# A change to a kernel

A Trainium2 kernel in raw Bass. Each change is traced through the code before it is run; then its result is given, and at the end why.

## The inputs

From the reference program:

~~~python
kernel_name = 'mk_decoder_postln_d2_seqx_r8_4f80f4'
~~~

The reference program's inputs, by name, type and shape:

~~~text
x: float32 [4, 256, 128]
ctx_1024: float32 [4, 256, 128]
L0_attn_w_in: float32 [128, 128]
L0_attn_w_x: float32 [128, 96]
L0_attn_w_dt: float32 [64, 128]
L0_attn_b_dt: float32 [128]
L0_attn_A_log: float32 [128, 16]
L0_attn_Dp: float32 [128]
L0_xattn_wq_w: float32 [128, 1024]
L0_xattn_wq_b: float32 [1024]
L0_xattn_wk_w: float32 [128, 1024]
L0_xattn_wk_b: float32 [1024]
L0_xattn_wv_w: float32 [128, 1024]
L0_xattn_wv_b: float32 [1024]
L0_xattn_mk: float32 [1, 128, 1024]
L0_xattn_mv: float32 [1, 128, 1024]
L0_xattn_wo_w: float32 [1024, 128]
L0_xattn_wo_b: float32 [128]
L0_ffn_in_proj_w: float32 [384, 128]
L0_ffn_in_proj_b: float32 [384]
L0_ffn_out_w: float32 [128, 128]
L0_ffn_out_b: float32 [128]
L0_ffn_ln1_g: float32 [128]
L0_ffn_ln1_b: float32 [128]
L0_ffn_router_w: float32 [8, 128]
L0_ffn_router_b: float32 [8]
L0_ffn_w1: float32 [8, 128, 128]
L0_ffn_b1: float32 [8, 128]
L0_ffn_w2: float32 [8, 128, 128]
L0_ffn_b2: float32 [8, 128]
L0_ffn_ln2_g: float32 [128]
L0_ffn_ln2_b: float32 [128]
L1_attn_gamma_in: float32 [128]
L1_attn_Wq: float32 [128, 1024]
L1_attn_Wk: float32 [128, 1024]
L1_attn_Wv: float32 [128, 1024]
L1_attn_gnn_w: float32 [2, 64, 64]
L1_attn_gnn_b: float32 [2, 64]
L1_attn_lin_w: float32 [64, 64]
L1_attn_lin_b: float32 [64]
L1_attn_Wo: float32 [1024, 128]
L1_attn_gamma_out: float32 [128]
L1_xattn_Wq: float32 [128, 128]
L1_xattn_bq: float32 [128]
L1_xattn_Wk: float32 [128, 128]
L1_xattn_bk: float32 [128]
L1_xattn_Wv: float32 [128, 128]
L1_xattn_bv: float32 [128]
L1_xattn_Wo: float32 [128, 128]
L1_xattn_bo: float32 [128]
L1_ffn_w1: float32 [512, 128]
L1_ffn_conv_w: float32 [512, 1, 3]
L1_ffn_conv_b: float32 [512]
L1_ffn_w2: float32 [128, 512]
~~~

## The kernel

This version passes the check below. Parts that the changes do not touch are left out, as marked.

~~~python
from contextlib import ExitStack
import concourse.bass as bass
from concourse import mybir
F32 = mybir.dt.float32
BF16 = mybir.dt.bfloat16
F16 = mybir.dt.float16
U32 = mybir.dt.uint32
ALU = mybir.AluOpType
ACT = mybir.ActivationFunctionType
AX = mybir.AxisListType
ds = bass.ds
P = 128
BATCH, SEQ, D = 4, 256, 128
TOK = BATCH * SEQ
TILES = TOK // P
BANK = 512
EPS = 1e-5
class Tally:
    def __init__(self, engine, sem, before=0):
        self.engine, self.sem, self.n, self.before = engine, sem, 0, before
    def add(self, instruction):
        instruction.then_inc(self.sem, 1)
        self.n += 1
    def settle(self):
        self.engine.wait_ge(self.sem, self.before + self.n)
    def step(self, instruction):
        self.add(instruction)
        self.settle()
class Resources:
    def __init__(self, nc, ctx, sems, tag):
        self.nc, self.ctx, self.sems, self.tag = nc, ctx, sems, tag
    def sb(self, name, shape, dt=F32):
        return self.ctx.enter_context(self.nc.sbuf_tensor(name, shape, dt))
    def sem(self, name):
        self.sems.append(self.nc.alloc_semaphore(name=f"{self.tag}_{name}"))
        return self.sems[-1]
class Weights:
# ... lines 38 to 40 left out
    def sb(self, name, shape):
        return self.ctx.enter_context(self.nc.sbuf_tensor(name, shape, F32))
    def load(self, sp):
        for dst, src in self.pairs:
# ... lines 45 to 55 left out
        self.x, self.xt = r.sb("x_rows", [P, TILES, D]), r.sb("x_cols", [P, TOK])
        self.ct = r.sb("ctx_cols", [P, TOK])
        self.ident, self.ones_row = r.sb("identity", [P, P]), r.sb("ones_row", [1, P])
        self.psum = ctx.enter_context(nc.psum_tensor("banks", [P, 8, BANK], F32))
def halves(ap):
    return ap.rearrange("p (h n) -> p h n", h=2)
def transpose_rows(nc, pe, src, src_ready, ident, banks, done):
    for t in range(TILES):
        if src_ready is not None:
            pe.wait_ge(src_ready[0], src_ready[1](t))
        ins = nc.tensor.transpose(banks[t // 4][:, (t % 4) * P:(t % 4 + 1) * P], src[:, t, :], ident)
        if t % 4 == 3:
            ins.then_inc(done, 1)
class NormBuffers:
    def __init__(self, r, tag):
        self.stats, self.mv = r.sb(f"{tag}_stats", [P, TILES, 6]), r.sb(f"{tag}_mean_var", [P, TILES, 2])
        self.ve, self.sd = r.sb(f"{tag}_var_eps", [P, TILES]), r.sb(f"{tag}_std", [P, TILES])
        self.rstd, self.shift = r.sb(f"{tag}_rstd", [P, TILES]), r.sb(f"{tag}_shift", [P, TILES])
        self.var_ready, self.sd_ready = r.sem(f"{tag}_var_ready"), r.sem(f"{tag}_sd_ready")
        self.scale_ready = r.sem(f"{tag}_scale_ready")
def norm_stats(nc, tally, b, rows):
    for t in range(TILES):
        tally.add(nc.vector.bn_stats(b.stats[:, t, :], rows[:, t, :]))
    tally.settle()
    for t in range(TILES):
        tally.add(nc.vector.bn_aggr(b.mv[:, t, :], b.stats[:, t, :]))
    tally.settle()
    nc.vector.tensor_scalar(b.ve[:], b.mv[:, :, 1], EPS, None, ALU.add).then_inc(b.var_ready, 1)
# ... lines 84 to 104 left out
DT_RANK, STATES = 64, 16
DT_MIN, DT_MAX = 0.001, 0.1
def selective_scan(nc, g, a):
    with ExitStack() as ctx:
        FIRST = 3
# ... lines 110 to 119 left out
        parts = r.sb("row_parts", [96, 1, TOK], BF16)
# ... lines 121 to 138 left out
        rsd = r.sb("ssm_rows", [P, TILES, D])
        nb = NormBuffers(r, "ssm_norm")
        loaded = {k: r.sem(f"loaded_{k}") for k in ("x", "ctx", "w", "small")}
        const_done, xt_psum, xt_ready, ct_psum, ct_ready = (r.sem(n) for n in (
            "const_done", "xt_psum", "xt_ready", "ct_psum", "ct_ready"))
# ... lines 144 to 152 left out
        dve_steps, act_steps, pool_steps, c_taken = (r.sem(n) for n in ("dve_steps", "act_steps", "pool_steps", "c_taken"))
        b_taken, skip_ready, inp_parts_last, soft_begun, dt_begun, inp_last_ready, half_summed = (r.sem(n) for n in (
            "b_taken", "skip_ready", "inp_parts_last", "soft_begun", "dt_begun", "inp_last_ready", "half_summed"))
        bank = [g.psum[:, i, :] for i in range(8)]
        pair = [g.psum[:, 2 * i:2 * i + 2, :] for i in range(4)]
        sums = bank[4:6]
        cols = lambda h: slice(h * BANK, (h + 1) * BANK)
# ... lines 160 to 414 left out
HEADS, DK, MEM = 16, 64, 128
PAIRS = HEADS // 2
KEYS = SEQ + MEM
KT = KEYS // P
QT = SEQ // P
VW = DK + 1
UNITS = 2 * BATCH
class MemoryWeights(Weights):
    def __init__(self, nc, ctx, a):
        super().__init__(nc, ctx, "xattn")
        self.w, self.wo = self.sb("xattn_w", [P, 3, HEADS * DK]), self.sb("wo", [P, PAIRS, D])
        self.bv, self.bo = self.sb("bv_all_rows", [P, HEADS * DK]), self.sb("bo_all_rows", [P, D])
        self.bqk = self.sb("bq_bk_cols", [P, 2, PAIRS])
        self.mk, self.mv = self.sb("mk_rows", [P, HEADS * DK]), self.sb("mv_rows", [P, HEADS, DK])
# ... lines 429 to 436 left out
        half = lambda name, shape: ctx.enter_context(nc.sbuf_tensor(name, shape, F16))
# ... lines 438 to 440 left out
        self.mk_hi, self.max_col = half("mk_cols_hi", [P, PAIRS, P]), [half(f"max_cols{i}", [P, P]) for i in range(2)]
        self.ident_h, self.ones, self.part_64 = (half(n, [P, P]) for n in ("identity_h", "xm_ones", "xm_64th"))
        self.high, self.wqk_lo_ready, self.wv_lo_ready, self.ct_lo_ready = (nc.alloc_semaphore(name=f"xattn_{n}") for n in (
            "high_parts", "wqk_lo_ready", "wv_lo_ready", "ct_lo_ready"))
        self.const_done, self.mk_psum, self.mk_hi_ready = (nc.alloc_semaphore(name=f"xattn_{n}") for n in (
# ... lines 446 to 473 left out
        w, w_hi, wo, bo, bv, mk, mv, bqk = given.w, given.w_hi, given.wo, given.bo, given.bv, given.mk, given.mv, given.bqk
        ct_hi, bv_parts = given.ct_hi, given.bv_parts
        w_lo, ct_lo, mk_hi, max_col = given.w_lo, given.ct_lo, given.mk_hi, given.max_col
        ident_h, ones, part_64 = given.ident_h, given.ones, given.part_64
# ... lines 478 to 490 left out
        rsum = [r.sb(f"x_inv_sums{i}", [P, 2]) for i in range(2)]
        on = [r.sb(f"out_normal{i}", [P, QT, HEADS, DK]) for i in range(2)]
        ont = [r.sb(f"out_cols{i}", [P, PAIRS, P]) for i in range(2)]
        rsd = r.sb("xattn_rows", [P, TILES, D])
        nb = NormBuffers(r, "xattn_norm")
        xt_psum, x_hi_ready, x_lo_ready, mk_lo_ready, x_biased = (r.sem(n) for n in (
            "xt_psum", "x_hi_ready", "x_lo_ready", "mk_lo_ready", "x_biased"))
        wqk_lo_ready, ct_lo_ready = given.wqk_lo_ready, given.ct_lo_ready
        bv_lo_ready, mv_hi_ready, mv_lo_ready, v_ones = (r.sem(n) for n in (
            "bv_lo_ready", "mv_hi_ready", "mv_lo_ready", "v_ones"))
        qk_psum, qk_hi_ready, qk_lo_ready, v_psum, v_hi_ready, v_lo_ready = (r.sem(n) for n in (
            "qk_psum", "qk_hi_ready", "qk_lo_ready", "v_psum", "v_hi_ready", "v_lo_ready"))
        rows_done, max_ready, max_turned, max_row_ready, scored, exp_ready, hi_ready, lo_ready = (r.sem(n) for n in (
            "rows_done", "max_ready", "max_turned", "max_row_ready", "scored", "exp_ready", "hi_ready", "lo_ready"))
        pv_done, rsum_ready, on_ready, on_turned, ont_ready, last_cols, y_psum, y_ready, steps_done = (r.sem(n) for n in (
            "pv_done", "rsum_ready", "on_ready", "on_turned", "ont_ready", "last_cols", "y_psum", "y_ready", "steps_done"))
        bank = [g.psum[:, i, :] for i in range(8)]
        row_banks, o_bank, qk_bank = g.psum[:, 0:2, :], bank[6], bank[7]
# ... lines 509 to 521 left out
        ring = [("x", 0), ("mk", 0)]
# ... lines 523 to 526 left out
        place = {what: s for s, what in enumerate(ring)}
        freed = {"x": (x_lo_ready, lambda i: 2), "mk": (mk_lo_ready, lambda i: 1), "unit": (hi_ready, lambda i: i + 1),
                 "v": (v_lo_ready, lambda i: i + 1), "turn": (ont_ready, lambda i: i + 1), "out": (y_ready, lambda i: i + 1)}
        banks_of = lambda what: g.psum[:, 2 + 2 * (place[what] % 2):4 + 2 * (place[what] % 2), :]
        flat = lambda z: z.rearrange("p h n -> p (h n)")
        block = ctx.enter_context(nc.Block())
        def wait_free(engine, what):
            s = place[what]
            if s >= 2:
                kind, i = ring[s - 2]
                engine.wait_ge(freed[kind][0], freed[kind][1](i))
# ... lines 538 to 549 left out
            def split_low(n):
                pool.wait_ge(hi_ready, n + 1)
                if n >= 3:
                    pool.wait_ge(pv_done, n - 2)
                nc.gpsimd.tensor_tensor(flat(e_lo[n % 3][:]), flat(e[n % 2][:]), flat(e_hi[n % 3][:]), ALU.subtract)\
                    .then_inc(lo_ready, 1)
# ... lines 556 to 665 left out
            def turn_out(t):
                wait_free(pe, ("turn", t))
                pe.wait_ge(on_ready, PAIRS * QT * (t // QT) + PAIRS * QT - QT + 1 + t % QT)
                for c in range(PAIRS):
                    ins = nc.tensor.transpose(banks_of(("turn", t))[:, c // 4, (c % 4) * P:(c % 4 + 1) * P],
                                              on[t // QT % 2][:, t % QT, 2 * c:2 * c + 2, :].rearrange("p h d -> p (h d)"),
                                              g.ident[:])
                    if c % 4 == 3:
                        ins.then_inc(on_turned, 1)
            def output(t):
                wait_free(pe, ("out", t))
                if t < LAST:
                    pe.wait_ge(ont_ready, t + 1)
                for c in range(PAIRS):
                    if t >= LAST and c % 4 == 0:
                        pe.wait_ge((ont_ready, last_cols)[c // 4], t + 1 if c == 0 else t - LAST + 1)
                    ins = nc.tensor.matmul(banks_of(("out", t))[:, 0, 0:D], ont[t % 2][:, c, :], wo[:, c, :],
                                           start=(c == 0), stop=(c == PAIRS - 1))
                ins.then_inc(y_psum, 1)
# ... lines 685 to 721 left out
            def exps(n):
                act.wait_ge(scored, n + 1)
                if n >= 2:
                    act.wait_ge(lo_ready, n - 1)
                if n >= 3:
                    act.wait_ge(pv_done, n - 2)
                nc.scalar.activation(e_hi[n % 3][:], banks_of(("unit", n))[:, :, 0:KEYS], ACT.Exp, scale=DK ** -0.5)
                nc.scalar.activation(e[n % 2][:], banks_of(("unit", n))[:, :, 0:KEYS], ACT.Exp, scale=DK ** -0.5)\
                    .then_inc(hi_ready, 1)
# ... lines 731 to 734 left out
            def copy_turned(t):
                act.wait_ge(on_turned, 2 * t + 2)
                if t >= 2:
                    act.wait_ge(y_psum, t - 1)
                nc.scalar.copy(ont[t % 2][:].rearrange("p (f c) m -> p f (c m)", f=2), banks_of(("turn", t)))\
                    .then_inc(ont_ready, 1)
# ... lines 741 to 775 left out
            def maxima(n):
                dve.wait_ge(rows_done, n + 1)
                if n >= 1:
                    dve.wait_ge(max_turned, n)
                nc.vector.tensor_reduce(max_col[n % 2][:].rearrange("p (h n) -> p h n", h=2)[:, :, 0],
                                        row_banks[:, :, 0:KEYS], AX.X, ALU.max, negate=True).then_inc(max_ready, 1)
# ... lines 782 to 799 left out
                nc.vector.tensor_copy(ont[t % 2][:, 4:8, :].rearrange("p c m -> p (c m)"), banks_of(("turn", t))[:, 1, :])\
# ... lines 801 to 807 left out
            def residual(t):
                dve.wait_ge(y_psum, t + 1)
                if t == 0:
                    dve.wait_ge(x_biased, 1)
                nc.vector.tensor_tensor(rsd[:, t, :], banks_of(("out", t))[:, 0, 0:D], g.x[:, t, :], ALU.add).then_inc(y_ready, 1)
                dve.wait_ge(y_ready, t + 1)
                steps.step(nc.vector.bn_stats(nb.stats[:, t, :], rsd[:, t, :]))
                steps.add(nc.vector.bn_aggr(nb.mv[:, t, :], nb.stats[:, t, :]))
# ... lines 816 to 848 left out
EXPERTS = 8
# ... lines 850 to 886 left out
        rsd = r.sb("ffn_rows", [P, TILES, D])
# ... lines 888 to 894 left out
        place = r.sb("best_places", [P, TILES, 8], U32)
# ... lines 896 to 902 left out
        nb = NormBuffers(r, "ffn_norm")
        x_biased, const_done, xt_psum, xt_ready, qkv_psum, qkv_ready = (r.sem(n) for n in (
            "x_biased", "const_done", "xt_psum", "xt_ready", "qkv_psum", "qkv_ready"))
        sub_ready, exp_ready, mixed_ready, mixed_psum, ont_ready, y_psum = (r.sem(n) for n in (
            "sub_ready", "exp_ready", "mixed_ready", "mixed_psum", "ont_ready", "y_psum"))
# ... lines 908 to 1155 left out
GHEADS, GK = 16, 64
GPAIRS = GHEADS // 2
# ... lines 1158 to 1183 left out
def graph_attention(nc, g, a):
    with ExitStack() as ctx:
# ... lines 1186 to 1189 left out
        GT = 2 * QT
        GU = 2 * GPAIRS
        HALF = GHEADS // 2
# ... lines 1193 to 1251 left out
        V_BANK = (6, 2, 3, 7, 4, 5, 6, 7)
# ... lines 1253 to 1331 left out
        def _(pe):
# ... lines 1333 to 1462 left out
            def propagate_feats(ch, t, i):
                b, s = t // 2, t % 2
                for half in range(2):
                    ring = i + half
                    fill_ring(ch, ring)
                    for hh in range(HALF):
                        head = HALF * half + hh
# ... lines 1470 to 1472 left out
            def chunk(ch):
# ... lines 1474 to 1490 left out
                def turn_out(k, t):
                    pe.wait_ge(on_ready, GU * ch + GPAIRS * (t // 2 + 1))
                    turn_wide(ch, k, on, t)
# ... lines 1494 to 1567 left out
        def _(act):
# ... lines 1569 to 1583 left out
            def values_high(ch, n):
                t, half = v_group(n)
                act.wait_ge(v_psum, 8 * ch + n + 1)
                nc.scalar.copy(v_hi[:, t, half_heads(half), 0:GK], heads(bank[V_BANK[n]])).then_inc(v_hi_ready, 1)
            def exps(n):
                act.wait_ge(max_ready, n + 1)
                if n >= 2:
                    act.wait_ge(turned, n - 1)
                    act.wait_ge(prod_ready, n - 1)
                for h in range(2):
                    for s, lo, hi in ((0, 0, 2 * P), (1, 2 * P, CK)):
                        ins = nc.scalar.activation(e[n % 2][:, h, lo:hi], bank[2 * (n % 2) + h][:, lo:hi], ACT.Exp,
                                                   bias=negmax[n % 2][:, s, h:h + 1])
                ins.then_inc(exp_ready, 1)
            def split_high(n):
                act.wait_ge(turned, n + 1)
                nc.scalar.copy(et_hi[:, n % GU], two_banks[2][:, :, 0:CK]).then_inc(et_hi_ready, 1)
            def copy_out(n):
                act.wait_ge(pv_done, n + 1)
                if n >= 3:
                    act.wait_ge(on_ready, n - 2)
                nc.scalar.copy(o_raw[n % 3][:].rearrange("p s h w -> p (s h w)"), bank[6][:, 0:4 * GW])\
                    .then_inc(o_ready, 1)
# ... lines 1607 to 1673 left out
        def _(dve):
# ... lines 1675 to 1693 left out
            def copy_values(ch, n):
                t, half = v_group(n)
# ... lines 1696 to 1698 left out
                nc.vector.tensor_copy(v[:, t, half_heads(half), :], heads(bank[V_BANK[n]])).then_inc(v_ready, 1)
            def maxima(n):
                dve.wait_ge(scored, n + 1)
                sb = two_banks[n % 2]
                nc.vector.tensor_reduce(negmax[n % 2][:, 0, :], sb[:, :, 0:2 * P], AX.X, ALU.max, negate=True)
                nc.vector.tensor_reduce(negmax[n % 2][:, 1, :], sb[:, :, 2 * P:CK], AX.X, ALU.max, negate=True)\
                    .then_inc(max_ready, 1)
            def split_low(n):
                dve.wait_ge(et_hi_ready, n + 1)
                nc.vector.tensor_tensor(et_lo[:, n % GU], two_banks[2][:, :, 0:CK], et_hi[:, n % GU], ALU.subtract)\
                    .then_inc(et_lo_ready, 1)
            def sum_diagonal(n):
                b, c = (n % GU) // GPAIRS, n % GPAIRS
                dve.wait_ge(prod_ready, n + 1)
                nc.vector.tensor_reduce(diag[:, 2 * b:2 * b + 2, 2 * c:2 * c + 2].rearrange("p s h -> p h s"),
                                        prod[n % 2][:], AX.X, ALU.add).then_inc(diag_ready, 1)
            def inverse_sums(n):
                b, c = (n % GU) // GPAIRS, n % GPAIRS
                dve.wait_ge(o_ready, n + 1)
                nc.vector.reciprocal(rsum[:, 2 * b:2 * b + 2, 2 * c:2 * c + 2], o_raw[n % 3][:, :, :, GK])\
                    .then_inc(rsum_ready, 1)
# ... lines 1720 to 1724 left out
            def take_feats(ch, t, i):
                for half in range(2):
                    ring, some = i + half, half_heads(half)
                    dve.wait_ge(filled, 24 * ch + ring + 1)
# ... lines 1729 to 1747 left out
            def chunk(ch):
# ... lines 1749 to 1767 left out
                dve.wait_ge(diag_ready, first + GU)
                dve.wait_ge(rsum_ready, first + GU)
# ... lines 1770 to 1813 left out
                nc.vector.tensor_tensor(y[:, GT * ch:GT * ch + GT, :], bank[7].rearrange("p (t c) -> p t c", c=D),
                                        const_rows[:].unsqueeze(1).broadcast_to([P, GT, D]), ALU.add)\
                    .then_inc(y_ready, 1)
# ... lines 1817 to 1822 left out
            dve.wait_ge(y_ready, 2)
            norm_stats(nc, ends, nb, y)
            norm_scale(nc, dve, ends, nb, 2)
            norm_apply(nc, ends, nb, y, xh)
            ends.step(nc.vector.tensor_tensor(xh[:], xh[:], gamma_out[:].unsqueeze(1).broadcast_to([P, TILES, D]),
                                              ALU.mult))
            ends.step(nc.vector.tensor_tensor(xh[:], xh[:], g.x[:], ALU.add))
            norm_stats(nc, ends, nb, xh)
            norm_scale(nc, dve, ends, nb, 3)
            norm_apply(nc, ends, nb, xh, g.x, VECTOR_TILES)
NHEADS, NK = 16, 8
NW = NK + 1
class NarrowWeights(Weights):
    def __init__(self, nc, ctx, a):
        super().__init__(nc, ctx, "narrow")
        self.w, self.bqk = self.sb("n_w", [P, 4, D]), self.sb("n_bqk", [P, 2])
        self.bv, self.bo = self.sb("n_bv", [P, D]), self.sb("n_bo", [P, D])
        self.pairs = [(self.w[:, j, :], a[f"L1_xattn_W{name}"]) for j, name in enumerate("qkvo")] + [
            (self.bqk[:, 0:1], a["L1_xattn_bq"]), (self.bqk[:, 1:2], a["L1_xattn_bk"]),
            (self.bv[:], every_row(a["L1_xattn_bv"])), (self.bo[:], every_row(a["L1_xattn_bo"])),
        ]
def narrow_attention(nc, g, a):
    with ExitStack() as ctx:
# ... lines 1846 to 2094 stand in the diff
CHUNKS = HID // P
MAGIC = 1.5 * 2 ** 23
LEAST = 1e-5
class QuantisedWeights(Weights):
    def __init__(self, nc, ctx, a):
        super().__init__(nc, ctx, "qffn")
        self.w1, self.w2 = self.sb("w1_cols", [P, HID]), self.sb("w2_cols", [P, HID])
        self.taps, self.cb = self.sb("taps", [P, CHUNKS, 3]), self.sb("conv_bias", [P, CHUNKS])
        self.pairs = [
            (self.w1[:], a["L1_ffn_w1"]), (self.w2[:].rearrange("p (c n) -> p c n", c=CHUNKS), a["L1_ffn_w2"]),
            (self.taps[:], a["L1_ffn_conv_w"]), (self.cb[:], a["L1_ffn_conv_b"]),
        ]
def quantised_ffn(nc, g, a):
    with ExitStack() as ctx:
        r = Resources(nc, ctx, g.sems, "qffn")
        given = g.quantised
# ... lines 2111 to 2119 left out
        scale = r.sb("row_scale", [P, TILES])
        back = r.sb("row_back", [P, TILES])
        xq = r.sb("x_quant", [P, TILES, D])
        xqt = r.sb("x_quant_cols", [P, TOK])
        conv = [r.sb(f"conv{i}", [P, TOK]) for i in range(2)]
        act_cols = r.sb("silu_cols", [P, CHUNKS, TOK])
# ... lines 2126 to 2131 left out
        rsd = r.sb("f_rows", [P, TILES, D])
# ... lines 2133 to 2135 left out
        xt_psum, xt_ready, h_psum, mid_ready, conv_ready, silu_ready = (r.sem(n) for n in (
            "xt_psum", "xt_ready", "h_psum", "mid_ready", "conv_ready", "silu_ready"))
        g_psum, rounded_ready, hq_ready, hq_psum, hqt_ready, y_psum = (r.sem(n) for n in (
            "g_psum", "rounded_ready", "hq_ready", "hq_psum", "hqt_ready", "y_psum"))
        dve_steps, pool_steps = (r.sem(n) for n in (
            "dve_steps", "pool_steps"))
        bank = [g.psum[:, i, :] for i in range(8)]
        pair = [g.psum[:, 2 * i:2 * i + 2, :] for i in range(4)]
        block = ctx.enter_context(nc.Block())
        @block.gpsimd
        def _(pool):
# ... lines 2147 to 2149 left out
            nc.gpsimd.affine_select(out=ident_b[:], in_=ident_b[:], compare_op=ALU.not_equal, fill=1.0, base=0,
                                    pattern=[[-1, P]], channel_multiplier=1).then_inc(const_done, 1)
        @block.tensor
        def _(pe):
# ... lines 2154 to 2159 left out
            pe.wait_ge(xt_ready, 2)
# ... lines 2161 to 2176 left out
            for grp in range(2):
                pe.wait_ge(hq_ready, grp + 1)
                for t in range(4):
                    for c in range(CHUNKS):
                        dst = bank[2 * grp + t // 2].bitcast(BF16)[:, (t % 2) * HID + c * P:(t % 2) * HID + (c + 1) * P]
# ... lines 2182 to 2184 left out
            for t in range(TILES):
# ... lines 2186 to 2190 left out
                if t % 4 == 3:
                    ins.then_inc(y_psum, 1)
        @block.scalar
        def _(act):
            act.wait_ge(xt_psum, 1)
            nc.scalar.copy(xqt[:, 0:BANK], bank[4]).then_inc(xt_ready, 1)
            given.wait(act)
            for c in range(CHUNKS):
# ... lines 2199 to 2201 left out
                nc.scalar.activation(halves(conv[c % 2][:]), pair[c % 2], ACT.Identity, scale=taps[:, c, 1:2],
                                     bias=cb[:, c:c + 1]).then_inc(mid_ready, 1)
# ... lines 2204 to 2215 left out
        def _(dve):
# ... lines 2217 to 2257 left out
            for grp in range(2):
                cols = slice(4 * grp, 4 * grp + 4)
# ... lines 2260 to 2339 left out
~~~

## The check

Each version is built for the chip and then run in the instruction-level simulator with its race detector on. The run must end, and the outputs must be finite and agree with the reference within bounds. A version can fail by a data race, a semaphore race, a deadlock, NaN or inf, wrong values, a read of memory that it has not written, or a refusal by the build. The simulator fills memory that was never written with NaN and refuses most reads of bytes that still belong to an earlier tile. The race detector takes semaphore waits and drains, with what follows from them, as order. Queue order serves between TensorE's matmuls and transposes, except in the row-tile case below; on another engine it does not order a compute instruction's write after an earlier compute instruction's read, whatever the distance. It also counts as data races, when nothing orders them, two engines on one PSUM bank and 32-partition quadrant, reads included; two matmuls from different row tiles of one tiling mode into one bank and quadrant; and two Pool instructions in which different Q7 cores both read or both write the same 16 partitions, the cores being counted from each operand's start partition. A wait on an engine's compute instruction covers its earlier compute instructions. Most reads of SBUF or PSUM bytes last written under another tensor's name are refused, padding included.

## Change 1, to the kernel above

~~~diff
--- before.py
+++ after.py
@@ -1846,249 +1846,292 @@
         r = Resources(nc, ctx, g.sems, "narrow")
         given = g.narrow
         w, bqk, bv, bo = given.w, given.bqk, given.bv, given.bo
-        sel = r.sb("head_rows", [P, NHEADS])
-        q, k = r.sb("nq_cols", [P, TOK]), r.sb("nk_cols", [P, TOK])
-        q_parts = [r.sb(f"nq_part{i}", [P, TOK], F16) for i in range(2)]
-        k_parts = [r.sb(f"nk_part{i}", [P, TOK], F16) for i in range(2)]
-        qm = [[r.sb(f"nq_head{i}_part{j}", [P, TOK], F16) for j in range(2)] for i in range(2)]
-        v = r.sb("n_value_rows", [P, TILES, NHEADS, NK])
-        v_both = r.sb("n_values_parts", [P, TILES, NHEADS, 2, NW], F16)
-        v_flat = v_both[:].rearrange("p t h y w -> p (t h y w)")
-        v_parts = [v_both[:, :, :, y, :] for y in range(2)]
-        e = [r.sb(f"n_probs{i}", [P, QT, SEQ]) for i in range(2)]
-        et = [[r.sb(f"n_probs_cols{i}_part{j}", [P, QT, SEQ], F16) for j in range(2)] for i in range(2)]
-        negmax = [r.sb(f"n_negmax{i}", [P, QT]) for i in range(4)]
-        o_both = r.sb("n_out_raw", [P, TILES, NHEADS, 2, NW])
-        o_heads = o_both[:].rearrange("p t h y w -> p t (h y w)")
-        o = r.sb("n_out_sum", [P, TILES * NHEADS, NW])
-        rsum = r.sb("n_rsum", [P, TILES, NHEADS])
+        GROUPS, GH = NHEADS // 4, 4
+        QUADS, STEPS = BATCH * GROUPS, 2 * BATCH * GROUPS
+        TERMS = 3 * NK
+        saved = nc.dram_tensor("narrow_parts", [2, 2, 2, P, BANK], F16, kind="Internal").ap()
+        parts = [[r.sb(f"n{name}_parts{half}", [P, 2, BANK], F16) for half in range(2)] for name in "qk"]
+        op = [[r.sb(f"n{name}_terms{half}", [P, GROUPS, BANK], F16) for half in range(2)] for name in "qk"]
+        v = r.sb("n_values", [P, TILES * NHEADS * NW + 32])
+        v_heads = v[:, 0:TILES * NHEADS * NW].rearrange("p (t h w) -> p t h w", t=TILES, w=NW)
+        e = [r.sb(f"n_probs{i}", [P, 2, QT, SEQ]) for i in range(4)]
+        max_col = [r.sb(f"n_max_cols{i}", [P, 2, QT]) for i in range(2)]
+        diag = [r.sb(f"n_max_diag{i}", [P, 2, QT, P], F16) for i in range(3)]
+        ident_h, ones_h = r.sb("n_identity_h", [P, P], F16), r.sb("n_ones_h", [P, P], F16)
+        oc = [r.sb(f"n_out_turned{i}", [P, SEQ]) for i in range(2)]
+        rsum = [r.sb(f"n_rsum{i}", [P, QT, GH]) for i in range(2)]
         on = r.sb("n_out", [P, TILES, D])
         ont = r.sb("n_out_cols", [P, TILES, P])
         rsd = r.sb("n_rows", [P, TILES, D])
         nb = NormBuffers(r, "narrow_norm")
-        x_biased, sel_ready, xt_psum, xt_ready, q_psum, q_ready = (r.sem(n) for n in (
-            "x_biased", "sel_ready", "xt_psum", "xt_ready", "q_psum", "q_ready"))
-        k_ready, v_psum, v_ready, v_ones, qm_ready, scored = (r.sem(n) for n in (
-            "k_ready", "v_psum", "v_ready", "v_ones", "qm_ready", "scored"))
-        max_ready, exp_ready, turned, et_hi_ready, et_lo_ready, pv_done = (r.sem(n) for n in (
-            "max_ready", "exp_ready", "turned", "et_hi_ready", "et_lo_ready", "pv_done"))
-        o_ready, on_ready, on_turned, ont_ready, y_psum, dve_steps = (r.sem(n) for n in (
-            "o_ready", "on_ready", "on_turned", "ont_ready", "y_psum", "dve_steps"))
-        pool_steps, q_hi_ready, k_hi_ready, v_hi_ready, lo_ready = (r.sem(n) for n in (
-            "pool_steps", "q_hi_ready", "k_hi_ready", "v_hi_ready", "lo_ready"))
-        PARTS = ((0, 0), (1, 0), (0, 1))
+        x_biased, consts_ready, v_ones, xt_psum = (r.sem(n) for n in ("x_biased", "consts_ready", "v_ones", "xt_psum"))
+        xt_ready = [r.sem(f"xt_ready{half}") for half in range(2)]
+        q_psum, k_psum, v_psum, q_hi_ready, k_hi_ready, v_ready = (r.sem(n) for n in (
+            "q_psum", "k_psum", "v_psum", "q_hi_ready", "k_hi_ready", "v_ready"))
+        parts_ready = [r.sem(f"{name}_parts_ready") for name in "qk"]
+        parts_saved = [[r.sem(f"{name}_parts_saved{half}") for half in range(2)] for name in "qk"]
+        terms_ready = [r.sem(f"terms_ready{half}") for half in range(2)]
+        rows_done, max_ready, diag_ready, scored, exp_ready, pv_done = (r.sem(n) for n in (
+            "rows_done", "max_ready", "diag_ready", "scored", "exp_ready", "pv_done"))
+        oc_ready, oc_turned, rsum_ready, on_ready, on_turned, ont_ready = (r.sem(n) for n in (
+            "oc_ready", "oc_turned", "rsum_ready", "on_ready", "on_turned", "ont_ready"))
+        y_psum, y_ready, dve_steps = (r.sem(n) for n in ("y_psum", "y_ready", "dve_steps"))
         bank = [g.psum[:, i, :] for i in range(8)]
-        pair = [g.psum[:, 2 * i:2 * i + 2, :] for i in range(4)]
-        score_bank = [bank[0], bank[1], bank[4], bank[5]]
-        HUNITS = 2 * BATCH
+        rows_pair, q_pair, k_pair, v_pair = (g.psum[:, i:i + 2, :] for i in (0, 2, 4, 6))
+        score_pair = [q_pair, k_pair]
+        o_bank, turn_bank = bank[6], bank[7]
+        place = lambda n: (n // 2 // GROUPS, n // 2 % GROUPS, n % 2)
+        half_of = lambda b: b // 2
+        tokens = lambda b: slice(b % 2 * SEQ, b % 2 * SEQ + SEQ)
+        head_rows = lambda hp, h: slice(32 * (2 * hp + h), 32 * (2 * hp + h) + TERMS)
+        turn_after = {2 * GROUPS * b + 2 * GROUPS + 3: b for b in range(BATCH)}
+        output_after = {2 * GROUPS * b + 2 * GROUPS + 5: b for b in range(BATCH)}
+        END = max(output_after) + 1
+        ring = []
+        for n in range(END):
+            if n % 2 == 0 and 0 <= (n - 4) // 2 < QUADS:
+                ring.append(("quad", (n - 4) // 2))
+            if n in turn_after:
+                ring.append(("turn", turn_after[n]))
+            if n in output_after:
+                ring.append(("out", output_after[n]))
+        freed = {"quad": (on_ready, lambda i: i + 1), "turn": (ont_ready, lambda i: i + 1),
+                 "out": (y_ready, lambda i: QT * (i + 1))}
         block = ctx.enter_context(nc.Block())
+        def wait_free(engine, what):
+            at = ring.index(what)
+            if at >= 1:
+                kind, i = ring[at - 1]
+                engine.wait_ge(freed[kind][0], freed[kind][1](i))
         @block.sync
         def _(sp):
+            for half in range(2):
+                for j in range(2):
+                    sp.wait_ge(parts_ready[j], half + 1)
+                    sp.dma_start(saved[j, half].rearrange("y p n -> p y n"), parts[j][half][:])\
+                        .then_inc(parts_saved[j][half], 16)
+                for j in range(2):
+                    sp.wait_ge(parts_saved[j][half], 16)
+                    for t in range(3):
+                        y = int(t == 1 + j)
+                        for i in range(GH):
+                            sp.dma_start(op[j][half][32 * i + t * NK:32 * i + (t + 1) * NK, :, :],
+                                         saved[j, half, y].rearrange("(g i d) n -> i d g n", g=GROUPS, d=NK)[i])\
+                                .then_inc(terms_ready[half], 16)
             g.quantised.load(sp)
         @block.gpsimd
         def _(pool):
-            steps = Tally(pool, pool_steps)
-            nc.gpsimd.memset(v_parts[0][:, :, :, NK], 1.0).then_inc(v_ones, 1)
-            nc.gpsimd.memset(v_parts[1][:, :, :, NK], 0.0).then_inc(v_ones, 1)
-            steps.step(nc.gpsimd.memset(sel[:], 1.0))
-            steps.step(nc.gpsimd.affine_select(out=sel[:], in_=sel[:], compare_op=ALU.is_ge, fill=0.0, base=0,
-                                               pattern=[[-NK, NHEADS]], channel_multiplier=1))
-            nc.gpsimd.affine_select(out=sel[:], in_=sel[:], compare_op=ALU.is_ge, fill=0.0, base=NK - 1,
-                                    pattern=[[NK, NHEADS]], channel_multiplier=-1).then_inc(sel_ready, 1)
-            pool.wait_ge(v_hi_ready, 1)
-            nc.gpsimd.tensor_tensor(v_parts[1][:, :, :, 0:NK], v[:], v_parts[0][:, :, :, 0:NK], ALU.subtract)\
-                .then_inc(lo_ready, 1)
-            pool.wait_ge(lo_ready, 3)
-            pool.wait_ge(sel_ready, 1)
-            def mask_queries(head, i):
-                for part in range(2):
-                    nc.gpsimd.tensor_tensor(qm[i][part][:], q_parts[part][:],
-                                            sel[:, ds(head, 1)].broadcast_to([P, TOK]), ALU.mult).then_inc(qm_ready, 1)
-            mask_queries(0, 0)
-            mask_queries(1, 1)
+            nc.gpsimd.memset(v_heads[:, :, :, NK], 1.0).then_inc(v_ones, 1)
+            nc.gpsimd.memset(v[:, TILES * NHEADS * NW:], 0.0).then_inc(v_ones, 1)
+            nc.gpsimd.memset(ones_h[:], 1.0).then_inc(consts_ready, 1)
+            nc.gpsimd.tensor_copy(ident_h[:], g.ident[:]).then_inc(consts_ready, 1)
             given.wait(pool)
             pool.wait_ge(xt_psum, 2)
             add_bias(nc, g.x, bo).then_inc(x_biased, 1)
-            with pool.Fori(0, NHEADS // 2 - 1) as p:
-                for h in range(2):
-                    pool.wait_ge(scored, HUNITS * p + BATCH * (h + 1))
-                    mask_queries(2 * p + 2 + h, h)
+            pool.wait_ge(consts_ready, 2)
+            def spread_maxima(n):
+                pool.wait_ge(max_ready, n + 1)
+                if n >= 3:
+                    pool.wait_ge(scored, n - 2)
+                flat = lambda z: z.rearrange("p h q n -> p (h q) n")
+                nc.gpsimd.tensor_tensor(flat(diag[n % 3][:]), ident_h[:].unsqueeze(1).broadcast_to([P, 2 * QT, P]),
+                                        max_col[n % 2][:].rearrange("p h q -> p (h q)").unsqueeze(2)
+                                        .broadcast_to([P, 2 * QT, P]), ALU.mult).then_inc(diag_ready, 1)
+            for n in range(STEPS):
+                spread_maxima(n)
         @block.tensor
         def _(pe):
             transpose_rows(nc, pe, g.x, None, g.ident[:], bank[0:2], xt_psum)
             given.wait(pe)
-            for j in range(2):
-                nc.tensor.matmul(bank[4 + j], w[:, 1, :], g.ct[:, j * BANK:(j + 1) * BANK], start=True, stop=True)
+            for half in range(2):
+                cols = slice(half * BANK, (half + 1) * BANK)
+                pe.wait_ge(xt_ready[half], 1)
+                nc.tensor.matmul(q_pair[:, half, :], w[:, 0, :], g.xt[:, cols], start=True, stop=True).then_inc(q_psum, 1)
+                nc.tensor.matmul(k_pair[:, half, :], w[:, 1, :], g.ct[:, cols], start=True, stop=True).then_inc(k_psum, 1)
             for t in range(TILES):
-                ins = nc.tensor.matmul(bank[6 + t // 4][:, (t % 4) * D:(t % 4 + 1) * D], g.ct[:, t * P:(t + 1) * P],
+                ins = nc.tensor.matmul(v_pair[:, t // 4, (t % 4) * D:(t % 4 + 1) * D], g.ct[:, t * P:(t + 1) * P],
                                        w[:, 2, :], start=True, stop=True)
             ins.then_inc(v_psum, 1)
-            pe.wait_ge(xt_ready, 2)
-            for j in range(2):
-                ins = nc.tensor.matmul(bank[2 + j], w[:, 0, :], g.xt[:, j * BANK:(j + 1) * BANK], start=True, stop=True)
-            ins.then_inc(q_psum, 1)
-            pe.wait_ge(v_ready, 1)
-            pe.wait_ge(v_ones, 2)
-            pe.wait_ge(lo_ready, 3)
-            def scores(b, h, i):
+            def row_scores(n):
+                b, c, hp = place(n)
+                if n >= 1:
+                    pe.wait_ge(max_ready, n)
+                if n in (0, STEPS // 2):
+                    pe.wait_ge(terms_ready[half_of(b)], 16 * 2 * 3 * GH)
+                queries, keys, at = op[0][half_of(b)], op[1][half_of(b)], tokens(b)
                 for qt in range(QT):
-                    at = b * SEQ + qt * P
-                    for n, (x, y) in enumerate(PARTS):
-                        ins = nc.tensor.matmul(score_bank[i][:, qt * SEQ:(qt + 1) * SEQ], qm[h][x][:, at:at + P],
-                                               k_parts[y][:, b * SEQ:(b + 1) * SEQ], start=(n == 0), stop=(n == 2))
+                    for h in range(2):
+                        part = head_rows(hp, h)
+                        ins = nc.tensor.matmul(rows_pair[:, h, qt * SEQ:(qt + 1) * SEQ],
+                                               queries[part, c, at.start + qt * P:at.start + (qt + 1) * P],
+                                               keys[part, c, at], start=True, stop=True)
+                ins.then_inc(rows_done, 1)
+            def scores(n):
+                b, c, hp = place(n)
+                if n == 0:
+                    pe.wait_ge(parts_ready[0], 2)
+                if n == 1:
+                    pe.wait_ge(parts_ready[1], 2)
+                if n >= 2:
+                    pe.wait_ge(exp_ready, n - 1)
+                dst, at = score_pair[n % 2], tokens(b)
+                queries, keys = op[0][half_of(b)], op[1][half_of(b)]
+                for kt in range(2):
+                    for h in range(2):
+                        part = head_rows(hp, h)
+                        nc.tensor.matmul(dst[:, h, kt * SEQ:(kt + 1) * SEQ],
+                                         keys[part, c, at.start + kt * P:at.start + (kt + 1) * P], queries[part, c, at],
+                                         start=(kt == 0), stop=False, skip_group_check=True)
+                pe.wait_ge(diag_ready, n + 1)
+                for h in range(2):
+                    for kt in range(2):
+                        ins = nc.tensor.matmul(dst[:, h, kt * SEQ:(kt + 1) * SEQ], ones_h[:],
+                                               diag[n % 3][:, h, :, :].rearrange("p q n -> p (q n)"),
+                                               start=False, stop=True, skip_group_check=True)
                 ins.then_inc(scored, 1)
-            def turn(u, i):
-                pe.wait_ge(exp_ready, u + 1)
+            def values(u):
+                b, c = u // GROUPS, u % GROUPS
+                pe.wait_ge(exp_ready, 2 * u + 2)
+                if u == 0:
+                    pe.wait_ge(v_ready, 2)
+                    pe.wait_ge(v_ones, 2)
+                else:
+                    pe.wait_ge(oc_ready, u)
+                for kt in range(2):
+                    for j in range(GH):
+                        head = ((2 * b + kt) * NHEADS + GH * c + j) * NW
+                        ins = nc.tensor.matmul(o_bank[32 * j:32 * (j + 1), 0:SEQ], v[:, head:head + 32],
+                                               e[(2 * u + j // 2) % 4][:, j % 2, kt, :], start=(kt == 0), stop=(kt == 1))
+                ins.then_inc(pv_done, 1)
+            def turn_quad(u):
+                wait_free(pe, ("quad", u))
+                if u == 0:
+                    pe.wait_ge(v_ready, 2)
+                pe.wait_ge(oc_ready, u + 1)
                 for qt in range(QT):
-                    for kt in range(2):
-                        ins = nc.tensor.transpose(bank[2 + i][:, (2 * qt + kt) * P:(2 * qt + kt + 1) * P],
-                                                  e[i][:, qt, kt * P:(kt + 1) * P], g.ident[:])
-                ins.then_inc(turned, 1)
-            def values(u, p, b, h, i):
-                pe.wait_ge(et_lo_ready, u + 1)
-                for qt in range(QT):
-                    for kt in range(2):
-                        head = ds(((QT * b + kt) * NHEADS + h) * 2 * NW + p * (4 * NW), 2 * NW)
-                        for x in range(2):
-                            ins = nc.tensor.matmul(bank[6 + i][:, qt * 2 * NW:(qt + 1) * 2 * NW],
-                                                   et[i][x][:, qt, kt * P:(kt + 1) * P], v_flat[:, head],
-                                                   start=(kt == 0 and x == 0), stop=(kt == 1 and x == 1))
-                ins.then_inc(pv_done, 1)
-            def pair_steps(p, first, more):
-                for j in range(HUNITS):
-                    u, n = HUNITS * p + j, (j + 1) % HUNITS
-                    h, b = n // BATCH, n % BATCH
-                    if j + 1 < HUNITS or more:
-                        if b == 0:
-                            pe.wait_ge(qm_ready, 4 * (p if n else p + 1) + 2 * h + 2)
-                        scores(b, h, n % 4)
-                    if not (first and j < 1):
-                        turn(u - 1, (j - 1) % 2)
-                    if not (first and j < 2):
-                        jj = (j - 2) % HUNITS
-                        values(u - 2, p if j >= 2 else p - 1, jj % BATCH, jj // BATCH, j % 2)
-            pe.wait_ge(qm_ready, 2)
-            scores(0, 0, 0)
-            pair_steps(0, True, True)
-            with pe.Fori(1, NHEADS // 2 - 1) as p:
-                pair_steps(p, False, True)
-            pair_steps(NHEADS // 2 - 1, False, False)
-            last = NHEADS // 2 * HUNITS
-            turn(last - 1, 1)
-            values(last - 2, NHEADS // 2 - 1, BATCH - 2, 1, 0)
-            values(last - 1, NHEADS // 2 - 1, BATCH - 1, 1, 1)
-            pe.wait_ge(on_ready, 1)
-            transpose_rows(nc, pe, on, None, g.ident[:], bank[2:4], on_turned)
-            pe.wait_ge(ont_ready, 2)
-            for t in range(TILES):
-                y = bank[t // 4][:, (t % 4) * D:(t % 4 + 1) * D]
-                ins = nc.tensor.matmul(y, ont[:, t, :], w[:, 3, :], start=True, stop=True)
-            ins.then_inc(y_psum, 1)
+                    ins = nc.tensor.transpose(turn_bank[:, qt * P:(qt + 1) * P], oc[u % 2][:, qt * P:(qt + 1) * P], g.ident[:])
+                ins.then_inc(oc_turned, 1)
+            def turn_out(b):
+                wait_free(pe, ("turn", b))
+                pe.wait_ge(on_ready, GROUPS * (b + 1))
+                for i in range(QT):
+                    ins = nc.tensor.transpose(turn_bank[:, i * P:(i + 1) * P], on[:, QT * b + i, :], g.ident[:])
+                ins.then_inc(on_turned, 1)
+            def output(b):
+                wait_free(pe, ("out", b))
+                pe.wait_ge(ont_ready, b + 1)
+                for i in range(QT):
+                    ins = nc.tensor.matmul(turn_bank[:, i * D:(i + 1) * D], ont[:, QT * b + i, :], w[:, 3, :],
+                                           start=True, stop=True)
+                ins.then_inc(y_psum, 1)
+            row_scores(0)
+            row_scores(1)
+            for n in range(END):
+                if n + 2 < STEPS:
+                    row_scores(n + 2)
+                if n < STEPS:
+                    scores(n)
+                if n % 2 == 1 and 0 <= (n - 3) // 2 < QUADS:
+                    values((n - 3) // 2)
+                if n % 2 == 0 and 0 <= (n - 4) // 2 < QUADS:
+                    turn_quad((n - 4) // 2)
+                if n in turn_after:
+                    turn_out(turn_after[n])
+                if n in output_after:
+                    output(output_after[n])
         @block.scalar
         def _(act):
             act.wait_ge(xt_psum, 1)
-            nc.scalar.copy(g.xt[:, 0:BANK], bank[0]).then_inc(xt_ready, 1)
+            nc.scalar.copy(g.xt[:, 0:BANK], bank[0]).then_inc(xt_ready[0], 1)
             given.wait(act)
-            act.wait_ge(v_psum, 1)
-            nc.scalar.activation(halves(k[:]), pair[2], ACT.Identity, bias=bqk[:, 1:2]).then_inc(k_ready, 1)
-            nc.scalar.activation(halves(k_parts[0][:]), pair[2], ACT.Identity, bias=bqk[:, 1:2]).then_inc(k_hi_ready, 1)
-            act.wait_ge(v_ready, 1)
-            nc.scalar.copy(v_parts[0][:, :, :, 0:NK], v[:]).then_inc(v_hi_ready, 1)
-            act.wait_ge(q_ready, 1)
-            nc.scalar.copy(q_parts[0][:], q[:]).then_inc(q_hi_ready, 1)
-            def exps(u, i, k, first):
-                act.wait_ge(max_ready, u + 1)
-                if not first:
-                    act.wait_ge(turned, u - 1)
-                for qt in range(QT):
-                    ins = nc.scalar.activation(e[i][:, qt, :], score_bank[k][:, qt * SEQ:(qt + 1) * SEQ], ACT.Exp,
-                                               bias=negmax[k][:, qt:qt + 1])
-                ins.then_inc(exp_ready, 1)
-            def split_high(u, i, first):
-                act.wait_ge(turned, u + 1)
-                if not first:
-                    act.wait_ge(pv_done, u - 1)
-                nc.scalar.copy(et[i][0][:].rearrange("p q n -> p (q n)"), bank[2 + i]).then_inc(et_hi_ready, 1)
-            def pair_steps(p, first):
-                for j in range(HUNITS):
-                    u = HUNITS * p + j
-                    exps(u, j % 2, j % 4, first and j < 2)
-                    if not (first and j < 1):
-                        split_high(u - 1, (j - 1) % 2, first and j < 3)
-            pair_steps(0, True)
-            with act.Fori(1, NHEADS // 2) as p:
-                pair_steps(p, False)
-            split_high(NHEADS // 2 * HUNITS - 1, 1, False)
-            act.wait_ge(on_turned, 1)
-            nc.scalar.copy(ont[:, 0:4, :].rearrange("p t c -> p (t c)"), bank[2]).then_inc(ont_ready, 1)
+            for half in range(2):
+                act.wait_ge(q_psum, half + 1)
+                nc.scalar.activation(parts[0][half][:, 0, :], q_pair[:, half, :], ACT.Identity, bias=bqk[:, 0:1])\
+                    .then_inc(q_hi_ready, 1)
+                act.wait_ge(k_psum, half + 1)
+                nc.scalar.activation(parts[1][half][:, 0, :], k_pair[:, half, :], ACT.Identity, bias=bqk[:, 1:2])\
+                    .then_inc(k_hi_ready, 1)
+            def exps(n):
+                act.wait_ge(scored, n + 1)
+                if n >= 4:
+                    act.wait_ge(pv_done, (n - 4) // 2 + 1)
+                nc.scalar.activation(e[n % 4][:].rearrange("p h k n -> p h (k n)"), score_pair[n % 2], ACT.Exp,
+                                     scale=NK ** -0.5).then_inc(exp_ready, 1)
+            def copy_quad(u):
+                act.wait_ge(pv_done, u + 1)
+                if u >= 2:
+                    act.wait_ge(oc_turned, u - 1)
+                nc.scalar.copy(oc[u % 2][:], o_bank[:, 0:SEQ]).then_inc(oc_ready, 1)
+            for n in range(2 * QUADS + 3):
+                if n < STEPS:
+                    exps(n)
+                if n % 2 == 1 and n >= 3:
+                    copy_quad((n - 3) // 2)
             norm_finish(nc, act, nb, 1, rsd, g.x)
         @block.vector
         def _(dve):
             steps = Tally(dve, dve_steps)
             dve.wait_ge(xt_psum, 2)
-            nc.vector.tensor_copy(g.xt[:, BANK:], bank[1]).then_inc(xt_ready, 1)
+            nc.vector.tensor_copy(g.xt[:, BANK:], bank[1]).then_inc(xt_ready[1], 1)
             given.wait(dve)
+            for half in range(2):
+                dve.wait_ge(q_hi_ready, half + 1)
+                nc.vector.scalar_tensor_tensor(parts[0][half][:, 1, :], q_pair[:, half, :], bqk[:, 0:1],
+                                               parts[0][half][:, 0, :], ALU.add, ALU.subtract).then_inc(parts_ready[0], 1)
+                dve.wait_ge(k_hi_ready, half + 1)
+                nc.vector.scalar_tensor_tensor(parts[1][half][:, 1, :], k_pair[:, half, :], bqk[:, 1:2],
+                                               parts[1][half][:, 0, :], ALU.add, ALU.subtract).then_inc(parts_ready[1], 1)
             dve.wait_ge(v_psum, 1)
-            for t in range(TILES):
-                ins = nc.vector.tensor_tensor(v[:, t].rearrange("p h d -> p (h d)"),
-                                              bank[6 + t // 4][:, (t % 4) * D:(t % 4 + 1) * D], bv[:], ALU.add)
-            ins.then_inc(v_ready, 1)
-            dve.wait_ge(q_psum, 1)
-            nc.vector.tensor_scalar(halves(q[:]), pair[1], bqk[:, 0:1], NK ** -0.5, ALU.add, ALU.mult)\
-                .then_inc(q_ready, 1)
-            dve.wait_ge(k_ready, 1)
-            dve.wait_ge(k_hi_ready, 1)
-            nc.vector.tensor_tensor(k_parts[1][:], k[:], k_parts[0][:], ALU.subtract).then_inc(lo_ready, 1)
-            dve.wait_ge(q_ready, 1)
-            dve.wait_ge(q_hi_ready, 1)
-            nc.vector.tensor_tensor(q_parts[1][:], q[:], q_parts[0][:], ALU.subtract).then_inc(lo_ready, 1)
-            def maxima(u, i):
-                dve.wait_ge(scored, u + 1)
-                nc.vector.tensor_reduce(negmax[i][:], score_bank[i].rearrange("p (q n) -> p q n", q=QT), AX.X, ALU.max,
+            for half in range(2):
+                nc.vector.tensor_tensor(v_heads[:, 4 * half:4 * half + 4, :, 0:NK],
+                                        v_pair[:, half, :].rearrange("p (t h d) -> p t h d", t=4, d=NK),
+                                        bv[:].rearrange("p (h d) -> p h d", d=NK).unsqueeze(1)
+                                        .broadcast_to([P, 4, NHEADS, NK]), ALU.add).then_inc(v_ready, 1)
+            def maxima(n):
+                dve.wait_ge(rows_done, n + 1)
+                if n >= 2:
+                    dve.wait_ge(diag_ready, n - 1)
+                nc.vector.tensor_reduce(max_col[n % 2][:], rows_pair.rearrange("p h (q n) -> p h q n", q=QT), AX.X, ALU.max,
                                         negate=True).then_inc(max_ready, 1)
-            def split_low(u, i):
-                dve.wait_ge(et_hi_ready, u + 1)
-                nc.vector.tensor_tensor(et[i][1][:].rearrange("p q n -> p (q n)"), bank[2 + i],
-                                        et[i][0][:].rearrange("p q n -> p (q n)"), ALU.subtract)\
-                    .then_inc(et_lo_ready, 1)
-            def copy_out(u, p, b, h, i):
-                dve.wait_ge(pv_done, u + 1)
-                nc.vector.tensor_copy(o_heads[:, QT * b:QT * b + QT, ds(h * 2 * NW + p * (4 * NW), 2 * NW)],
-                                      bank[6 + i][:, 0:QT * 2 * NW].rearrange("p (q w) -> p q w", q=QT))\
-                    .then_inc(o_ready, 1)
-            def pair_steps(p, first, more):
-                for j in range(HUNITS):
-                    u, n = HUNITS * p + j, (j + 1) % HUNITS
-                    if j + 1 < HUNITS or more:
-                        maxima(u + 1, n % 4)
-                    if not (first and j < 1):
-                        split_low(u - 1, (j - 1) % 2)
-                    if not (first and j < 2):
-                        jj = (j - 2) % HUNITS
-                        copy_out(u - 2, p if j >= 2 else p - 1, jj % BATCH, jj // BATCH, j % 2)
-            maxima(0, 0)
-            pair_steps(0, True, True)
-            with dve.Fori(1, NHEADS // 2 - 1) as p:
-                pair_steps(p, False, True)
-            pair_steps(NHEADS // 2 - 1, False, False)
-            last = NHEADS // 2 * HUNITS
-            split_low(last - 1, 1)
-            copy_out(last - 2, NHEADS // 2 - 1, BATCH - 2, 1, 0)
-            copy_out(last - 1, NHEADS // 2 - 1, BATCH - 1, 1, 1)
-            dve.wait_ge(o_ready, last)
-            both = o_both[:].rearrange("p t h y w -> p (t h) y w")
-            steps.step(nc.vector.tensor_tensor(o[:], both[:, :, 0, :], both[:, :, 1, :], ALU.add))
-            steps.step(nc.vector.reciprocal(rsum[:].rearrange("p t h -> p (t h)"), o[:, :, NK]))
-            nc.vector.tensor_tensor(on[:].rearrange("p t (h d) -> p (t h) d", d=NK), o[:, :, 0:NK],
-                                    rsum[:].rearrange("p t h -> p (t h)").unsqueeze(2)
-                                    .broadcast_to([P, TILES * NHEADS, NK]), ALU.mult).then_inc(on_ready, 1)
-            dve.wait_ge(on_turned, 2)
-            nc.vector.tensor_copy(ont[:, 4:8, :].rearrange("p t c -> p (t c)"), bank[3]).then_inc(ont_ready, 1)
-            dve.wait_ge(y_psum, 1)
-            dve.wait_ge(x_biased, 1)
-            eights = lambda z: z.rearrange("p (h t) c -> p h (t c)", h=2)
-            steps.step(nc.vector.tensor_tensor(eights(rsd[:]), eights(g.x[:]), pair[0], ALU.add))
-            norm_stats(nc, steps, nb, rsd)
+            def normalise(u):
+                b, c = u // GROUPS, u % GROUPS
+                dve.wait_ge(oc_turned, u + 1)
+                o = turn_bank[:, 0:QT * P].rearrange("p (q j w) -> p q j w", q=QT, j=GH)
+                nc.vector.reciprocal(rsum[u % 2][:], o[:, :, :, NK]).then_inc(rsum_ready, 1)
+                dve.wait_ge(rsum_ready, u + 1)
+                nc.vector.tensor_tensor(on[:, QT * b:QT * b + QT, c * 32:(c + 1) * 32].rearrange("p q (j d) -> p q j d", j=GH),
+                                        o[:, :, :, 0:NK], rsum[u % 2][:].unsqueeze(3).broadcast_to([P, QT, GH, NK]),
+                                        ALU.mult).then_inc(on_ready, 1)
+            def copy_turned(b):
+                dve.wait_ge(on_turned, b + 1)
+                nc.vector.tensor_copy(ont[:, QT * b:QT * b + QT, :].rearrange("p t n -> p (t n)"), turn_bank[:, 0:QT * P])\
+                    .then_inc(ont_ready, 1)
+            def residual(b):
+                dve.wait_ge(y_psum, b + 1)
+                if b == 0:
+                    dve.wait_ge(x_biased, 1)
+                for t in range(QT * b, QT * b + QT):
+                    nc.vector.tensor_tensor(rsd[:, t, :], turn_bank[:, t % QT * D:(t % QT + 1) * D], g.x[:, t, :], ALU.add)\
+                        .then_inc(y_ready, 1)
+                for t in range(QT * b, QT * b + QT):
+                    dve.wait_ge(y_ready, t + 1)
+                    steps.add(nc.vector.bn_stats(nb.stats[:, t, :], rsd[:, t, :]))
+                steps.settle()
+                for t in range(QT * b, QT * b + QT):
+                    steps.add(nc.vector.bn_aggr(nb.mv[:, t, :], nb.stats[:, t, :]))
+            maxima(0)
+            maxima(1)
+            for n in range(END):
+                if n + 2 < STEPS:
+                    maxima(n + 2)
+                if n % 2 == 0 and 0 <= (n - 4) // 2 < QUADS:
+                    normalise((n - 4) // 2)
+                if n in turn_after:
+                    copy_turned(turn_after[n])
+                if n in output_after:
+                    residual(output_after[n])
+            steps.settle()
+            nc.vector.tensor_scalar(nb.ve[:], nb.mv[:, :, 1], EPS, None, ALU.add).then_inc(nb.var_ready, 1)
             norm_scale(nc, dve, steps, nb, 1)
             norm_apply(nc, steps, nb, rsd, g.x, VECTOR_TILES)
 HID = 512
~~~

### Trace

1. Hunks in order.
 - Buffers: the head mask, `q`, `k`, `qm`, `et` and `o_both` go. Added are a DRAM tensor `saved`, fp16 `parts` and `op`, a padded fp32 `v`, four `e`, two `max_col`, three `diag`, `ident_h`, `ones_h`, two `oc` and two `rsum`.
 - Semaphores: new per-half and per-stage ones.
 - PSUM: banks 0-1 hold row scores, 2-3 and 4-5 scores, 6 the value product, 7 a turn ring.
 - SP: `parts` go to DRAM and return to `op`, then `g.quantised.load(sp)`.
 - Pool: constants, the bias, 32 `spread_maxima`.
 - PE: projections, `row_scores`, `scores`, `values`, `turn_quad`, `turn_out`, `output`.
 - ACT: high parts, `exps`, `copy_quad`. DVE: low parts, values, maxima, normalise, residual, statistics per batch.

2. Space. New per-partition bytes: parts 8192, op 16384, v 4736, e 16384, diag 3072, constants 512, oc 2048, three row buffers 12288, about 64 KB. Old: q/k 8192, parts 8192, qm 8192, v 4096, v_both 4608, e and et 8192, o_both 9216, o 4608, rows 12288, about 67.6 KB. The section shrinks.

3. DMA round trip. Each `parts[j][half]` is [128,2,512] and the destination view is the same. SP waits `parts_ready[j] >= half+1`, incremented by DVE's low part, which itself waited for ACT's high part. The read back waits for the full 16 on a semaphore of its own. `saved[j,half,y]` as `(g i d) n`, taken at i, is [8,4,512] and fits `op[32i+8t : +8, :, :]`. Count: 2·3·4 = 24 DMAs, 384, and PE waits `16 * 2 * 3 * GH` = 384, the complete total. The Trainium skill (DMA page) warns that shared semaphores mislead at intermediate values; only the total is used here. Closed.

4. Terms. For q, y is (0,1,0); for k it is (0,0,1). Products: hi·hi, lo·hi, hi·lo. Rows 24-31 of each strip are never written; are they read? `head_rows` stops at +24. Closed. Head of group c, strip j is 4c+j, and `values` uses `GH * c + j` with `e[(2u + j//2) % 4][:, j % 2]`, where n = 2u+hp. Consistent.

5. Projections. PE waits `xt_ready[0]`, then `[1]`, so the ACT read of bank 0 and the DVE read of bank 1 are over before `row_scores(0)`. DVE reads bank 2 after `q_hi_ready >= 1`, while ACT is on bank 4 and then 3. DVE reads bank 4 after `k_hi_ready`. No bank is shared at one time. `scores(0)` overwrites banks 2-3 after `parts_ready[0] >= 2`, `scores(1)` banks 4-5 after `parts_ready[1] >= 2`; both cover the ACT reads too. Each vector instruction has one PSUM tensor input, which is legal.

6. Row tiles. `row_scores(0)` uses strip 0 into bank 0 and strip 1 into bank 1. `row_scores(1)` uses strips 2 and 3 into the same banks: do they overlap? `if n >= 1: pe.wait_ge(max_ready, n)` requires the reduction of step 0, which waited `rows_done`. Closed. In `scores(n)` bank h gets one strip for both kt, and the pair's next user, n+2, has the same hp and waits `exp_ready >= n+1`.

7. Accumulation. In `scores`, kt=0 starts and clears the bank's bits. kt=1 with `start=False` meets clear bits on columns 256-511 and overwrites. The `ones_h` products then add to both. This matches the zero-region rule of the Trainium skill (PSUM page). The `ones_h` product uses all 128 rows, so it is in another tiling mode than the 32-row strips; the named collision concerns different row tiles of one mode, and the two are adjacent in the PE queue, whose matmuls complete in program order. Whether the detector regards a strip against the full array as "across row tiles" is the remaining doubt; both instructions include the same strip.

8. Mathematics of the shift. `diag[p,h,q,n]` is identity times the negative maximum, so the sum over p is the negative maximum of query n, equal for every key. Its fp16 rounding is common to numerator and denominator and cancels. `exps` scales by 8^-0.5 after the shift. Dimensions: dst is key by (kt, query), `e` is [key, h, kt, query]; agrees.

9. `diag`/`max_col` reuse. `spread_maxima(3)` waits `scored >= 1`, the reader of `diag[0]`. `maxima(2)` waits `diag_ready >= 1`, the reader of `max_col[0]`. At n=31: `scored >= 29`, `diag_ready >= 30`. `ones_h` precedes, since Pool waits `consts_ready >= 2` before any `diag_ready`. All Pool operands start at partition 0, so no core split differs.

10. Values. The last `head` is (7·16+15)·9 = 1143, and +32 = 1175, inside 1184. Padding 1152-1183 is memset and `v_ones >= 2` is awaited; data columns by `v_ready >= 2`. Four column quadrants of bank 6 each have their own start at kt=0, and per-quadrant bits keep the interleaved groups apart. Extra columns give finite numbers. `e` reuse: `exps(4)` waits `pv_done >= 1`, `exps(31)` waits 14, which is `values(13)`, reader of steps 26-27. Correct.

11. Quads. `values(u)` waits `oc_ready >= u`; `oc[u%2]` waits `oc_turned >= u-1`, i.e. quad u-2. The turned layout is q=2, j=4, w=32, with column 8 the sum. `rsum[u%2]` is rewritten at u+2 on DVE, where queue order gives no write-after-read. DVE first waits `oc_turned >= u+3`; `turn_quad(u+2)` waited on the previous ring entry, whose DVE increment is at or after quad u+1's use. Closed.

12. Ring: q0..q3 at n=4,6,8,10, turn0 at 11, q4 at 12, out0 at 13, q5 at 14; at the end q15 34, turn3 35, out3 37, END 38. `turn_quad(4)` waits `ont_ready >= 1`, `output(0)` waits `on_ready >= 5`, `turn_quad(5)` waits `y_ready >= 2`. Each is supplied by DVE at n=11, 12, 13 in the same order.

13. Deadlock trial. PE at n=4: `row_scores(6)` needs `max_ready` 6 (DVE n=3, needing `diag_ready` 4, needing `scored` 1). `scores(4)` needs `exp_ready` 3. `turn_quad(0)` needs `oc_ready` 1, from ACT after `exps(3)`, needing `scored` 4. At n=6 `row_scores(8)` needs `maxima(7)`, after `normalise(0)`, which needs PE's n=4 turn. At n=16, PE waits `terms_ready[1]`, whose DMAs need only early parts. No cycle.

14. Tail. The residual of batch b waits `y_psum >= b+1` and `x_biased`; statistics wait `y_ready >= t+1`; `settle` precedes the aggregates; a final `settle` precedes `nb.ve`. `var_ready` gets one increment, as from `norm_stats`. The norm overwrites `g.x` only after these. Six semaphores more than before are allocated; the lines that release semaphores are left out, so the total cannot be formed.

15. Weighing. No fault found. The riskiest new access is the full-array `ones_h` product added over a strip product in one bank; step 7 closes it on mode and PE program order. The reuse of banks 0-1 by other strips is closed by `pe.wait_ge(max_ready, n)`. A pass is forecast.

Verdict before the run: it passes the check (chance of passing: 80 in 100).

### Result

The version passed the check.

## Why change 1 passed

A near version failed with a semaphore race:

~~~text
SemaphoreRace: DVE (I-12750) increments semaphore 170:narrow_xt_ready from 1 to 2 and is not ordered after PE (I-11839)'s wait for it >= 1, which can be met by Activation (I-12593) (incremented it to 1) and also by this update: on hardware the wait may pass after either.
~~~

From that version to this one:

~~~diff
--- before.py
+++ after.py
@@ -1865,6 +1865,6 @@
         rsd = r.sb("n_rows", [P, TILES, D])
         nb = NormBuffers(r, "narrow_norm")
-        x_biased, consts_ready, v_ones, xt_psum, xt_ready = (r.sem(n) for n in (
-            "x_biased", "consts_ready", "v_ones", "xt_psum", "xt_ready"))
+        x_biased, consts_ready, v_ones, xt_psum = (r.sem(n) for n in ("x_biased", "consts_ready", "v_ones", "xt_psum"))
+        xt_ready = [r.sem(f"xt_ready{half}") for half in range(2)]
         q_psum, k_psum, v_psum, q_hi_ready, k_hi_ready, v_ready = (r.sem(n) for n in (
             "q_psum", "k_psum", "v_psum", "q_hi_ready", "k_hi_ready", "v_ready"))
@@ -1946,5 +1946,5 @@
             for half in range(2):
                 cols = slice(half * BANK, (half + 1) * BANK)
-                pe.wait_ge(xt_ready, half + 1)
+                pe.wait_ge(xt_ready[half], 1)
                 nc.tensor.matmul(q_pair[:, half, :], w[:, 0, :], g.xt[:, cols], start=True, stop=True).then_inc(q_psum, 1)
                 nc.tensor.matmul(k_pair[:, half, :], w[:, 1, :], g.ct[:, cols], start=True, stop=True).then_inc(k_psum, 1)
@@ -2043,5 +2043,5 @@
         def _(act):
             act.wait_ge(xt_psum, 1)
-            nc.scalar.copy(g.xt[:, 0:BANK], bank[0]).then_inc(xt_ready, 1)
+            nc.scalar.copy(g.xt[:, 0:BANK], bank[0]).then_inc(xt_ready[0], 1)
             given.wait(act)
             for half in range(2):
@@ -2073,5 +2073,5 @@
             steps = Tally(dve, dve_steps)
             dve.wait_ge(xt_psum, 2)
-            nc.vector.tensor_copy(g.xt[:, BANK:], bank[1]).then_inc(xt_ready, 1)
+            nc.vector.tensor_copy(g.xt[:, BANK:], bank[1]).then_inc(xt_ready[1], 1)
             given.wait(dve)
             for half in range(2):
~~~

The weakest place is the start of the projections. Two engines turn `bank[0]` and `bank[1]` into the halves of `g.xt`: ACT copies columns 0 to 511 after `act.wait_ge(xt_psum, 1)`, and DVE copies the rest after `dve.wait_ge(xt_psum, 2)`. Nothing orders the two copies. PE now waits between the halves, and its first product reads only ACT's half.

In the near version both copies incremented one `xt_ready`, and PE waited `half + 1`. The message names that wait `>= 1`, met by Activation (I-12593) but also by DVE (I-12750). Had DVE come first, PE could have read `g.xt[:, 0:BANK]` before ACT wrote it. The rule comes from the message: a threshold that either of two unordered increments can meet without the other names neither. Here `xt_ready` is a list, and `pe.wait_ge(xt_ready[half], 1)` has exactly one increment that can meet it. The kernel before the change also shared the name, but waited `pe.wait_ge(xt_ready, 2)`, the full total.

The other new counters keep to the rule. `parts_ready[j]` is raised only by DVE, in queue order. `terms_ready[half]` is awaited at 16·24 = 384, its full total, which fits the Trainium skill's warning that only the full DMA count shows that all data landed.

The trace in hindsight. The forecast was right. Step 5 held the deciding place, quoting waits on `xt_ready[0]` and `[1]`, but it used them only for the reads of banks 0 and 1. It never asked which engine's increment meets each wait, so the near version's race was not tested.

Step 13 is false in "At n=16, PE waits `terms_ready[1]`": the step counts loop trips, and `row_scores(16)` is issued at trip 14 through `row_scores(n + 2)`. The conclusion stands, since those DMAs need only the early parts.

The pass settles step 7's doubt about strip and full-array products in one bank, for this checker only; a chip run is not run. Step 14 left the semaphore total to lines left out; the build accepted it.

To carry over. When a change makes a consumer wait for each half separately, and different engines produce the halves, check, for every partial threshold on a shared semaphore, that each increment it does not count is ordered after the wait or after the increments it counts.
